# A change to a kernel

A Trainium2 kernel in raw Bass. Each change is traced through the code before it is run; then its result is given, and at the end why.

## The inputs

The reference program's inputs, by name, type and shape:

~~~text
x: float32 [128, 64, 384]
adj: float32 [128, 64, 64]
L0_gnn_Wl: float32 [2, 384, 384]
L0_gnn_bl: float32 [2, 384]
L0_gnn_Ws: float32 [2, 384, 384]
L0_gnn_bs: float32 [2, 384]
L0_gnn_Wr: float32 [2, 384, 384]
L0_gnn_br: float32 [2, 384]
L0_gnn_ln_w: float32 [2, 384]
L0_gnn_ln_b: float32 [2, 384]
L1_gnn_W_left: float32 [384, 384]
L1_gnn_b_left: float32 [384]
L1_gnn_W_self: float32 [384, 384]
L1_gnn_b_self: float32 [384]
L1_gnn_W_right: float32 [384, 384]
L1_gnn_b_right: float32 [384]
L1_gnn_gamma: float32 [384]
L1_gnn_beta: float32 [384]
~~~

## The kernel

This version passes the check below. Parts that the changes do not touch are left out, as marked.

~~~python
import concourse.bass as bass
from concourse import mybir
from contextlib import ExitStack
F32 = mybir.dt.float32
F32R = mybir.dt.float32r
ALU = mybir.AluOpType
ACT = mybir.ActivationFunctionType
AX = mybir.AxisListType
P = 128
NODES = 64
D = 384
CH = D // P
DX = D + 2
TILES = 64
PAIRS = TILES // 2
PHASES = 3
STEPS = PHASES * PAIRS
SCALE = float(D) ** -0.5
LN_EPS = 1e-5
GNN_EPS = 1e-12
GUARD = 1e-10
WARM_UP = 3
HI, LO = 0, 1
LEFT, RIGHT, SELF = 0, 1, 2
ROW_GAMMA, ROW_BETA, ROW_LEFT, ROW_RIGHT, ROW_SELF = range(5)
PIECES = 3 * CH
Q = 32
QUARTERS = P // Q
RUN = 2 * CH * Q
PASSES = ((HI, HI), (HI, LO), (LO, HI))
HALVES = (slice(0, NODES), slice(NODES, P))
class Step:
    def __init__(self, phase, half, parity):
        self.half, self.parity = half, parity
        self.n = 2 * half + parity
        self.phase = self.n // PAIRS if isinstance(half, int) else phase
        self.g = self.n - PAIRS * self.phase
        self.bounded = self.phase != 1
        self.normal = self.n - (PAIRS if self.phase == 2 else 0)
    def before_bounded(self):
        return self.normal if self.bounded else PAIRS
    def ahead(self, k):
        parity = self.parity + k
        return Step(self.phase, self.half + parity // 2, parity % 2)
    def exists(self):
        return not isinstance(self.n, int) or 0 <= self.n < STEPS
    def tile(self, k):
        return 2 * self.n + k
    def slot(self, k):
        return bass.ds(2 * self.g + k, 1)
def at_least(eng, sem, value):
    if not isinstance(value, int) or value > 0:
        eng.wait_ge(sem, value)
PIECES_IN = {1: 2, PAIRS - 4: 1, PAIRS - 3: 2, PAIRS - 2: 2, PAIRS - 1: 2}
def pieces_of(s):
    if not isinstance(s.n, int) or s.phase + 1 == PHASES or s.g not in PIECES_IN:
        return []
    first = sum(count for g, count in PIECES_IN.items() if g < s.g)
    return [(s.phase + 1, first + i) for i in range(PIECES_IN[s.g])]
# ... lines 60 to 67 left out
        for half in (last - 1, last):
            body(Step(phase, half, 0))
            body(Step(phase, half, 1))
def adj_gnn_program(nc, x, adj, weights, vectors, identity, triangles, out):
    x_pairs = x.rearrange("(g k p) d -> g p k d", k=2, p=P)
    out_pairs = out.rearrange("(g k p) d -> g p k d", k=2, p=P)
    squares = nc.dram_tensor("squares", (2, P, QUARTERS, RUN), F32, kind="Internal").ap()
    ctx = ExitStack()
    with ctx:
        def sb(name, shape, dt=F32):
            return ctx.enter_context(nc.sbuf_tensor(name, shape, dt))
        def bank(name):
            return ctx.enter_context(nc.psum_tensor(name, [P, 512], F32))
        def sem(name):
            return ctx.enter_context(nc.semaphore(name))
# ... lines 83 to 87 left out
        tri = sb("tri", [P, 5, NODES])
# ... lines 89 to 91 left out
        side_parts = sb("side_parts", [P, 2, 2, DX], F32R)
        score = sb("score", [P, 2, NODES])
        edge = sb("edge", [P, 2, NODES])
        cross = sb("cross", [P, 2, P], F32R)
        own_edge = sb("own_edge", [P, 2, NODES])
        edge_block = sb("edge_block", [P, 2, 2, P])
        attn_t = sb("attn_t", [P, 2, 2, 2, P], F32R)
        adj_in = sb("adj_in", [P, 2, NODES])
        context = sb("context", [P, 2, D])
        row_max = sb("row_max", [P, 2])
        total = sb("total", [P, 2, 2])
        diag = sb("diag", [P, 2, 2])
        den = sb("den", [P, 2])
# ... lines 105 to 115 left out
        minus_half, ln_eps, gate = scalars[:, 0:2], scalars[:, 2:4], scalars[:, 4:8]
        ident = ident_r[:, :].bitcast(F32)
        first_raw = rows[:, TILES - PIECES:TILES]
        side_bank = [[bank("left_bank0"), bank("left_bank1")], [bank("right_bank0"), bank("right_bank1")]]
        context_bank = [bank("context_bank0"), bank("context_bank1")]
        score_bank = bank("score_bank")
        edge_bank = bank("edge_bank")
        first_bank = [edge_bank, score_bank]
        scores4 = score_bank[:, :].rearrange("p (k a j) -> p k a j", k=2, a=2)
        source = nodes[:, :].rearrange("p (k d) -> p k d", k=2)
        source_blocks = nodes[:, :].rearrange("p (n q y) -> p q n y", q=QUARTERS, y=Q)
        moved = nodes[:, :].rearrange("p (a e) -> p a e", a=QUARTERS)
# ... lines 128 to 135 left out
        adj_arrived = sem("adj_arrived")
# ... lines 137 to 160 left out
        cross_turned = sem("cross_turned")
        score_summed = sem("score_summed")
        max_done = sem("max_done")
        shift_done = sem("shift_done")
        exp_done = sem("exp_done")
        edge_done = sem("edge_done")
        own_done = sem("own_done")
        diag_done = sem("diag_done")
        den_done = sem("den_done")
        den_sq_done = sem("den_sq_done")
        blocks_placed = sem("blocks_placed")
        edges_moved = sem("edges_moved")
        attn_hi = sem("attn_hi")
        attn_lo = sem("attn_lo")
        side_product = [sem("left_product"), sem("right_product")]
# ... lines 176 to 182 left out
        context_product = sem("context_product")
# ... lines 184 to 190 left out
        def vector_row(phase, v, extra=0):
            return vector_rows[:, phase % 2, v * D:(v + 1) * D + extra]
        def node_rows(s, part):
            return node_t[:, s.parity, :, :, part].rearrange("p k c (a r) -> p (k c) a r", r=Q)
        def piece_part(phase, i, part):
            return weight[:, phase % 2, i // CH, i % CH, part]
        block = ctx.enter_context(nc.Block())
        @block.sync
        def _(sp):
            def load_x(s):
                at_least(sp, in_stats_done, 2 * s.n - 2)
                sp.dma_start(rows[:, bass.ds(2 * s.g, 2), :],
                             x_pairs[bass.ds(s.g, 1)].rearrange("g p k d -> p (g k) d")).then_inc(x_in[s.parity], 16)
            def load_residual(s):
                at_least(sp, post_done, s.tile(0) - 2)
                sp.dma_start(rows[:, bass.ds(2 * s.g, 2), :],
                             x_pairs[bass.ds(s.g, 1)].rearrange("g p k d -> p (g k) d")).then_inc(residual_in[s.parity], 16)
            def load_adj(s):
                at_least(sp, edge_done, s.n)
                sp.dma_start(adj_in[:, :, :], adj[int(s.bounded), :, bass.ds(2 * s.g, 2), :]).then_inc(adj_arrived, 16)
            def load_piece(phase, i):
                n = (phase - 1) * PIECES + i
                at_least(sp, piece_lo, n - 1)
                sp.dma_start(piece[:, n % 2], weights[phase, i]).then_inc(piece_in[n % 2], 16)
            def load_bias_rows(phase):
                if phase > 1:
                    for side in (LEFT, RIGHT):
                        sp.wait_ge(side_seeded[side], 2 * PAIRS * (phase - 1))
                    sp.wait_ge(self_seeded, 2 * PAIRS * (phase - 1))
                sp.dma_start(vector_rows[:, phase % 2, ROW_LEFT * D:(ROW_SELF + 1) * D].rearrange("p (v d) -> p v d", d=D),
                             vectors[phase, ROW_LEFT:ROW_SELF + 1].partition_broadcast(P)).then_inc(bias_rows_in[phase % 2], 16)
            def load_norm_rows(phase):
                if phase > 1:
                    sp.wait_ge(post_done, 2 * PAIRS * (phase - 1))
                sp.dma_start(vector_rows[:, phase % 2, ROW_GAMMA * D:(ROW_BETA + 1) * D].rearrange("p (v d) -> p v d", d=D),
                             vectors[phase, ROW_GAMMA:ROW_BETA + 1].partition_broadcast(P)).then_inc(norm_rows_in[phase % 2], 16)
            def store(s):
                at_least(sp, post_done, s.tile(2))
                sp.dma_start(out_pairs[bass.ds(s.g, 1)].rearrange("g p k d -> p (g k) d"), rows[:, bass.ds(2 * s.g, 2), :])\
                  .then_inc(out_written[s.parity], 16)
            def write_squares(s):
                sp.dma_start(squares[s.parity], turned[:, :, :]).then_inc(squares_out, 16)
            def read_squares(s):
                for q in range(QUARTERS):
                    sp.dma_start(moved[q * Q:(q + 1) * Q], squares[s.parity].rearrange("(a y) q e -> q y a e", y=Q)[q])\
                      .then_inc(nodes_in, 16)
            def body(s):
                prev, nxt, after, third, fourth = s.ahead(-1), s.ahead(1), s.ahead(2), s.ahead(3), s.ahead(4)
                if fourth.exists() and fourth.phase == 0:
                    load_x(fourth)
                if nxt.exists():
                    load_adj(nxt)
                for phase, i in pieces_of(s):
                    load_piece(phase, i)
                if s.phase == 1:
                    load_residual(s)
                if isinstance(s.n, int) and s.g == PAIRS - 3 and s.phase + 1 < PHASES:
                    load_bias_rows(s.phase + 1)
                    load_norm_rows(s.phase + 1)
                if third.exists():
                    sp.wait_ge(nodes_turned, third.n - 1)
                elif after.exists():
                    sp.wait_ge(node_lo, after.n)
                    sp.wait_ge(squares_out, 16 * (after.n - 1))
                if after.exists():
                    read_squares(after)
                if third.exists():
                    write_squares(third)
                if prev.exists() and prev.phase == 2:
                    store(prev)
            def load_first(w):
                sp.dma_start(first_raw[:, w * CH:(w + 1) * CH], weights[0, w * CH:(w + 1) * CH].rearrange("c p e -> p c e"))\
                  .then_inc(first_in[w], 16)
            def load_first_bias(w):
                sp.dma_start(vector_row(0, ROW_LEFT + w), vectors[0, ROW_LEFT + w].partition_broadcast(P)).then_inc(first_bias_in[w], 16)
# ... lines 266 to 271 left out
            load_adj(Step(0, 0, 0))
            sp.dma_start(tri[:, :, :], triangles).then_inc(triangles_in, 16)
            load_first(SELF)
            load_first_bias(SELF)
# ... lines 276 to 282 left out
            for k in range(2):
                sp.wait_ge(post_done, final.tile(k) + 1)
                sp.dma_start(out_pairs[final.g, :, k], rows[:, 2 * final.g + k]).then_inc(out_written[final.parity], 16)
            sp.wait_ge(out_written[0], 16 * PAIRS // 2)
            sp.wait_ge(out_written[1], 16 * (PAIRS // 2 + 1))
        @block.tensor
        def _(pe):
            def transpose_first(s):
                at_least(pe, score_summed, 2 * s.n)
                for k in range(2):
                    pe.wait_ge(source_ready, s.tile(k) + 1)
                    for c in range(CH):
                        mm = nc.tensor.transpose(first_bank[k][:, c * P:(c + 1) * P], source[:, k, c * P:(c + 1) * P], ident)
                    mm.then_inc(first_moved, 1)
            def scores(s):
                pe.wait_ge(node_hi, s.n + 1)
                pe.wait_ge(node_lo, s.n + 1)
                at_least(pe, score_summed, 2 * s.n)
                for k in range(2):
                    for c in range(CH):
                        t = node_t[:, s.parity, k, c].rearrange("p a r -> p (a r)")
                        mm = nc.tensor.matmul(score_bank[:, k * 256:(k + 1) * 256], t[:, 0:P], t,
                                              start=(k == 0 and c == 0), stop=(c == CH - 1), skip_group_check=True)
                mm.then_inc(scored, 1)
            def turn_cross(s):
                pe.wait_ge(cross_copied, s.n + 1)
                for k in range(2):
                    mm = nc.tensor.matmul(score_bank[:, k * 256:k * 256 + P], cross[:, k], ident_r[:, :],
                                          start=False, stop=True, skip_group_check=True)
                mm.then_inc(cross_turned, 1)
            def edges_ready(s):
                pe.wait_ge(blocks_placed, s.n + 1)
                pe.wait_ge(attn_lo, s.n)
            def transpose_edges(s, k, ul):
                at = (2 * k + ul) * P
                mm = nc.tensor.transpose(edge_bank[:, at:at + P], edge_block[:, k, ul], ident)
                if (k, ul) == (1, 1):
                    mm.then_inc(edges_moved, 1)
            def project(s, k, w, bank, done, edges=False):
                for c in range(CH):
                    for a, b in PASSES:
                        mm = nc.tensor.matmul(bank[:, 0:D], node_t[:, s.parity, k, c, a], weight[:, s.phase % 2, w, c, b],
                                              start=False, stop=(c, a) == (CH - 1, LO), skip_group_check=True)
                        if (c, a) == (CH - 1, LO):
                            mm.then_inc(done, 1)
                        if edges and c < 2 and a == HI:
                            transpose_edges(s, c, b)
            def weights_split(s, k, w):
                if isinstance(s.n, int) and s.g == 0 and k == 0:
                    if s.phase == 0:
                        pe.wait_ge(first_lo[w], CH)
                    else:
                        pe.wait_ge(piece_lo, (s.phase - 1) * PIECES + (w + 1) * CH)
            def project_side(s, k, side, edges=False):
                pe.wait_ge(node_hi, s.n + 1)
                pe.wait_ge(node_lo, s.n + 1)
                pe.wait_ge(side_seeded[side], s.tile(k) + 1)
                weights_split(s, k, side)
                if edges:
                    edges_ready(s)
                project(s, k, side, side_bank[side][k], side_product[side], edges=edges)
            def project_self(s, k):
                pe.wait_ge(self_seeded, s.tile(k) + 1)
                weights_split(s, k, SELF)
                project(s, k, SELF, context_bank[k], self_product)
            def weigh(s, k):
                pe.wait_ge(attn_hi, s.n + 1)
                pe.wait_ge(attn_lo, s.n + 1)
                pe.wait_ge(self_scaled, s.tile(k) + 1)
                for side in (RIGHT, LEFT):
                    triangle = 1 - side if s.bounded else side
                    pe.wait_ge(side_hi[side], s.tile(k) + 1)
                    pe.wait_ge(side_lo[side], s.tile(k) + 1)
                    for a, b in PASSES:
                        mm = nc.tensor.matmul(context_bank[k][:, 0:DX], attn_t[:, a, k, triangle], side_parts[:, side, b],
                                              start=False, stop=(side == LEFT and a == LO), skip_group_check=True)
                mm.then_inc(context_product, 1)
            def body(s):
                prev, nxt = s.ahead(-1), s.ahead(1)
                project_side(s, 0, RIGHT)
                if prev.exists():
                    weigh(prev, 1)
                project_side(s, 0, LEFT, edges=not s.bounded)
                if isinstance(s.n, int) and s.n == 0:
                    transpose_first(nxt)
                project_self(s, 0)
                if nxt.exists():
                    scores(nxt)
                project_side(s, 1, RIGHT)
                if nxt.exists():
                    turn_cross(nxt)
                weigh(s, 0)
                project_side(s, 1, LEFT)
                project_self(s, 1)
            def open_bank(bank):
                return nc.tensor.matmul(bank[:, :], edge_block[:, 0, 0],
                                        edge_block[:, :, :, :].rearrange("p k u r -> p (k u r)"), start=True, stop=True)
            pe.wait_ge(consts_set, 1)
            for k in range(2):
                open_bank(side_bank[RIGHT][k])
                open_bank(side_bank[LEFT][k])
                mm = open_bank(context_bank[k])
            mm.then_inc(banks_open, 1)
            pe.wait_ge(ident_rounded, 1)
            start = Step(0, 0, 0)
            transpose_first(start)
# ... lines 389 to 394 left out
        def _(act):
            def fill_source(s, k):
                if isinstance(s.n, int) and s.n in (1, 2):
                    act.wait_ge(first_moved, 2 * s.n)
                elif isinstance(s.n, int) and s.n == 3:
                    act.wait_ge(nodes_turned, 1)
                elif not isinstance(s.n, int) or s.n > 3:
                    act.wait_ge(node_lo, s.n - 1)
                if s.phase == 1:
                    nc.scalar.activation(source[:, k:k + 1], rows[:, s.slot(k)], ACT.Relu).then_inc(source_ready, 1)
                else:
                    act.wait_ge(in_shift_done, s.normal + 1)
                    nc.scalar.activation(source[:, k:k + 1], rows[:, s.slot(k)], ACT.Relu, bias=in_shift[:, k:k + 1],
                                         scale=in_rstd[:, k:k + 1]).then_inc(source_ready, 1)
            def split_nodes(s):
                act.wait_ge(nodes_in, 16 * QUARTERS * (s.n - 1))
                nc.scalar.activation(node_rows(s, HI), moved_rows, ACT.Copy).then_inc(node_hi, 1)
            def split_first_nodes(s):
                for k in range(2):
                    act.wait_ge(first_moved, s.tile(k) + 1)
                    nc.scalar.activation(node_t[:, s.parity, k, :, HI], first_bank[k][:, 0:D].rearrange("p (c r) -> p c r", c=CH), ACT.Copy)\
                      .then_inc(first_rounded if k == 0 else node_hi, 1)
            def copy_cross(s):
                act.wait_ge(scored, s.n + 1)
                at_least(act, score_summed, 2 * s.n)
                nc.scalar.activation(cross[:, :, :], scores4[:, :, 1, :], ACT.Copy).then_inc(cross_copied, 1)
            def exponentials(s):
                if s.bounded:
                    act.wait_ge(score_summed, 2 * s.n + 2)
                else:
                    act.wait_ge(shift_done, s.n + 1 - PAIRS)
                at_least(act, den_done, s.tile(0) - 2)
                for k in range(2):
                    nc.scalar.activation(score[:, k], score[:, k], ACT.Exp, scale=SCALE,
                                         accum_out=total[:, s.parity, k:k + 1]).then_inc(exp_done, 1)
            def split_edges(s):
                if s.bounded:
                    act.wait_ge(blocks_placed, s.n + 1)
                    at_least(act, context_product, s.tile(0))
                    blocks = edge_block[:, :, :, :].rearrange("p k u r -> p (k u r)")
                else:
                    act.wait_ge(edges_moved, s.n + 1 - PAIRS)
                    blocks = edge_bank[:, :]
                nc.scalar.activation(attn_t[:, HI].rearrange("p k u r -> p (k u r)"), blocks, ACT.Copy).then_inc(attn_hi, 1)
            def bias_row_here(s, k, w):
                if isinstance(s.n, int) and s.g == 0 and k == 0:
                    act.wait_ge(first_bias_in[w] if s.phase == 0 else bias_rows_in[s.phase % 2], 16)
            def seed_side(s, k, side):
                bias_row_here(s, k, side)
                at_least(act, side_lo[side], s.tile(k) - 1)
                nc.scalar.activation(side_bank[side][k][:, 0:D], vector_row(s.phase, ROW_LEFT + side), ACT.Copy)\
                  .then_inc(side_seeded[side], 1)
            def split_side(s, k, side):
                act.wait_ge(side_product[side], s.tile(k) + 1)
                at_least(act, context_product, s.tile(k))
                nc.scalar.activation(side_parts[:, side, HI, 0:D], side_bank[side][k][:, 0:D], ACT.Copy).then_inc(side_hi[side], 1)
            def seed_self(s, k):
                bias_row_here(s, k, SELF)
                at_least(act, centred, s.tile(k) - 1)
                nc.scalar.activation(context_bank[k][:, 0:DX], vector_row(s.phase, ROW_SELF, 2), ACT.Copy)\
                  .then_inc(self_seeded, 1)
            def scale_self(s, k):
                act.wait_ge(self_product, s.tile(k) + 1)
                act.wait_ge(diag_done, s.n + 1)
                nc.scalar.activation(context_bank[k][:, 0:DX], context_bank[k][:, 0:DX], ACT.Identity,
                                     scale=diag[:, s.parity, k:k + 1]).then_inc(self_scaled, 1)
            def split_piece(phase, i):
                n = (phase - 1) * PIECES + i
                act.wait_ge(piece_in[n % 2], 16 * (n // 2 + 1))
                nc.scalar.activation(piece_part(phase, i, HI), piece[:, n % 2], ACT.Copy).then_inc(piece_hi, 1)
            def split_first(w):
                act.wait_ge(first_in[w], 16)
                for i in range(w * CH, (w + 1) * CH):
                    nc.scalar.activation(piece_part(0, i, HI), first_raw[:, i], ACT.Copy).then_inc(first_hi[w], 1)
            def first_step(s):
                nxt, second, third = s.ahead(1), s.ahead(2), s.ahead(3)
# ... lines 471 to 490 left out
            def body(s):
                if isinstance(s.n, int) and s.n == 0:
                    return first_step(s)
                nxt, third = s.ahead(1), s.ahead(3)
                pieces = pieces_of(s)
                if nxt.exists():
                    split_nodes(nxt)
                split_side(s, 0, RIGHT)
                seed_self(s, 0)
                if third.exists():
                    fill_source(third, 0)
                    fill_source(third, 1)
                if s.bounded:
                    split_edges(s)
                split_side(s, 0, LEFT)
                if not s.bounded:
                    split_edges(s)
                seed_side(s, 1, RIGHT)
                scale_self(s, 0)
                if nxt.exists():
                    copy_cross(nxt)
                seed_side(s, 1, LEFT)
                if len(pieces) > 0:
                    split_piece(*pieces[0])
                split_side(s, 1, RIGHT)
                seed_self(s, 1)
                if nxt.exists():
                    exponentials(nxt)
                    seed_side(nxt, 0, RIGHT)
                split_side(s, 1, LEFT)
                if len(pieces) > 1:
                    split_piece(*pieces[1])
                if nxt.exists():
                    seed_side(nxt, 0, LEFT)
                scale_self(s, 1)
            act.wait_ge(identity_in, 16)
            nc.scalar.activation(ident_r[:, :], context[:, 0, 0:P], ACT.Copy).then_inc(ident_rounded, 1)
            start = Step(0, 0, 0)
            fill_source(start, 0)
            fill_source(start, 1)
            split_first_nodes(start)
            act.wait_ge(banks_open, 1)
            seed_side(start, 0, RIGHT)
            split_first(RIGHT)
# ... lines 535 to 543 left out
        def _(dve):
            def input_stats(s, k):
                if s.phase == 0:
                    dve.wait_ge(x_in[s.parity], 16 * (s.half + 1))
                at_least(dve, in_rstd_done, s.normal)
                nc.vector.bn_stats(in_stats[:, k], rows[:, s.slot(k)]).then_inc(in_stats_raw, 1)
            def gather_input(s, k):
                dve.wait_ge(in_stats_raw, 2 * s.normal + k + 1)
                nc.vector.memset(gate[:, k:k + 1], 0.0)
                nc.vector.bn_aggr(in_moments[:, k], in_stats[:, k]).then_inc(in_stats_done, 1)
            def input_shift(s):
                dve.wait_ge(in_rstd_done, s.normal + 1)
                at_least(dve, source_ready, s.tile(0))
                nc.vector.scalar_tensor_tensor(in_shift[:, :], in_moments[:, :, 0], -1.0, in_rstd[:, :],
                                               ALU.mult, ALU.mult).then_inc(in_shift_done, 1)
            def turn_nodes(s):
                dve.wait_ge(source_ready, s.tile(2))
                at_least(dve, squares_out, 16 * (s.n - 2))
                nc.vector.transpose(turned[:, :, :], source_blocks).then_inc(nodes_turned, 1)
            def split_nodes(s):
                dve.wait_ge(node_hi, s.n + 1)
                nc.vector.tensor_tensor(node_rows(s, LO), moved_rows, node_rows(s, HI).bitcast(F32), ALU.subtract).then_inc(node_lo, 1)
            def split_first_nodes(s):
                for k in range(2):
# ... lines 568 to 571 left out
                    mm = nc.vector.tensor_tensor(node_t[:, s.parity, k, :, LO],
                                                 first_bank[k][:, 0:D].rearrange("p (c r) -> p c r", c=CH),
                                                 node_t[:, s.parity, k, :, HI].bitcast(F32), ALU.subtract)
                mm.then_inc(node_lo, 1)
            def sum_scores(s):
                dve.wait_ge(cross_turned, s.n + 1)
                for h, half in enumerate(HALVES):
                    nc.vector.tensor_tensor(score[half], scores4[half, :, 0, h * NODES:(h + 1) * NODES],
                                            cross[half, :, h * NODES:(h + 1) * NODES].bitcast(F32),
                                            ALU.add).then_inc(score_summed, 1)
            def row_maximum(s):
                dve.wait_ge(score_summed, 2 * s.n + 2)
                nc.vector.tensor_reduce(row_max[:, :], score[:, :, :], op=ALU.max, axis=AX.X).then_inc(max_done, 1)
            def shift_scores(s):
                dve.wait_ge(max_done, s.n + 1 - PAIRS)
                nc.vector.tensor_tensor(score[:, :, :], score[:, :, :],
                                        row_max[:, :].unsqueeze(2).to_broadcast([P, 2, NODES]),
                                        ALU.subtract).then_inc(shift_done, 1)
            def mask_edges(s):
                dve.wait_ge(exp_done, 2 * s.n + 2)
                dve.wait_ge(adj_arrived, 16 * (s.n + 1))
                at_least(dve, blocks_placed, s.n)
                at_least(dve, own_done, s.n)
                nc.vector.tensor_tensor(edge[:, :, :], score[:, :, :], adj_in[:, :, :], ALU.mult).then_inc(edge_done, 1)
            def denominator(s, k):
                dve.wait_ge(context_product, s.tile(k) + 1)
                dve.wait_ge(exp_done, 2 * s.n + 2)
                at_least(dve, den_sq_done, s.n)
                nc.vector.scalar_tensor_tensor(den[:, k:k + 1], total[:, s.parity, k:k + 1], GUARD, context_bank[k][:, D:D + 1],
                                               ALU.mult, ALU.add).then_inc(den_done, 1)
            def diagonal(s):
                dve.wait_ge(own_done, s.n + 1)
                nc.vector.tensor_reduce(diag[:, s.parity], own_edge[:, :, :], op=ALU.add, axis=AX.X).then_inc(diag_done, 1)
            def squared_denominator(s):
                dve.wait_ge(den_done, s.tile(2))
                at_least(dve, spread_done, s.n)
                nc.vector.tensor_tensor(den_sq[:, :], den[:, :], den[:, :], ALU.mult).then_inc(den_sq_done, 1)
            def split_first(w):
                for i in range(CH):
                    dve.wait_ge(first_hi[w], i + 1)
                    nc.vector.tensor_tensor(piece_part(0, w * CH + i, LO), first_raw[:, w * CH + i],
                                            piece_part(0, w * CH + i, HI).bitcast(F32), ALU.subtract).then_inc(first_lo[w], 1)
            def split_edges(s):
                dve.wait_ge(attn_hi, s.n + 1)
                blocks = edge_block[:, :, :, :].rearrange("p k u r -> p (k u r)") if s.bounded else edge_bank[:, :]
                nc.vector.tensor_tensor(attn_t[:, LO].rearrange("p k u r -> p (k u r)"), blocks,
                                        attn_t[:, HI].rearrange("p k u r -> p (k u r)").bitcast(F32),
                                        ALU.subtract).then_inc(attn_lo, 1)
            def split_side(s, k, side):
                dve.wait_ge(side_hi[side], s.tile(k) + 1)
                nc.vector.tensor_tensor(side_parts[:, side, LO, 0:D], side_bank[side][k][:, 0:D],
                                        side_parts[:, side, HI, 0:D].bitcast(F32), ALU.subtract).then_inc(side_lo[side], 1)
            def context_stats(s, k):
                dve.wait_ge(context_product, s.tile(k) + 1)
                nc.vector.bn_stats(stats[:, k], context_bank[k][:, 0:D]).then_inc(stats_done, 1)
            def gather_moments(s, k):
                dve.wait_ge(stats_done, s.tile(k) + 1)
                nc.vector.memset(gate[:, 2 + k:3 + k], 0.0)
                nc.vector.bn_aggr(moments[:, k], stats[:, k]).then_inc(moments_done, 1)
            def spreads(s):
                dve.wait_ge(moments_done, s.tile(2))
                dve.wait_ge(den_sq_done, s.n + 1)
                nc.vector.scalar_tensor_tensor(spread[:, :], den_sq[:, :], GNN_EPS, moments[:, :, 1],
                                               ALU.mult, ALU.add).then_inc(spread_done, 1)
            def centre(s, k):
                if isinstance(s.n, int) and s.g == 0:
                    dve.wait_ge(norm_rows_in[s.phase % 2], 16 * (s.phase // 2 + 1))
                dve.wait_ge(moments_done, s.tile(k) + 1)
                at_least(dve, post_done, s.tile(k) - 1)
                nc.vector.scalar_tensor_tensor(context[:, k], context_bank[k][:, 0:D], moments[:, k, 0:1],
                                               vector_row(s.phase, ROW_GAMMA),
                                               ALU.subtract, ALU.mult).then_inc(centred, 1)
            def norm(s, k):
                dve.wait_ge(rstd_done, s.n + 1)
                dve.wait_ge(centred, s.tile(k) + 1)
                to, done = (rows[:, s.slot(k)], post_done) if s.phase == 0 else (context[:, k:k + 1], normed)
                nc.vector.scalar_tensor_tensor(to, context[:, k:k + 1], rstd[:, k:k + 1],
                                               vector_row(s.phase, ROW_BETA).unsqueeze(1),
                                               ALU.mult, ALU.add).then_inc(done, 1)
            def residual(s, k):
                dve.wait_ge(normed, s.tile(k) + 1 - 2 * PAIRS)
                if s.phase == 1:
                    dve.wait_ge(residual_in[s.parity], 16 * (s.half + 1 - PAIRS // 2))
                nc.vector.scalar_tensor_tensor(rows[:, s.slot(k)], context[:, k:k + 1], 0.0, rows[:, s.slot(k)], ALU.max, ALU.add).then_inc(post_done, 1)
            def gather_stats(s):
                for k in range(2):
                    input_stats(s, k)
                    gather_input(s, k)
# ... lines 660 to 682 left out
            def body(s):
                if isinstance(s.n, int) and s.n == 0:
                    return first_step(s)
                prev, nxt, third, fourth = s.ahead(-1), s.ahead(1), s.ahead(3), s.ahead(4)
                diagonal(s)
                if nxt.exists():
                    split_nodes(nxt)
                if prev.exists():
                    context_stats(prev, 1)
                    denominator(prev, 1)
                split_side(s, 0, RIGHT)
                if prev.exists():
                    gather_moments(prev, 1)
                    squared_denominator(prev)
                    spreads(prev)
                if third.exists():
                    turn_nodes(third)
                split_side(s, 0, LEFT)
                split_edges(s)
                if prev.exists():
                    centre(prev, 1)
                if fourth.exists() and fourth.bounded:
                    input_stats(fourth, 0)
                    input_stats(fourth, 1)
                if prev.exists():
                    norm(prev, 0)
                if nxt.exists():
                    sum_scores(nxt)
                if nxt.exists() and not nxt.bounded:
                    row_maximum(nxt)
                    shift_scores(nxt)
                if fourth.exists() and fourth.bounded:
                    gather_input(fourth, 0)
                    gather_input(fourth, 1)
                if prev.exists() and prev.phase > 0:
                    residual(prev, 0)
                split_side(s, 1, RIGHT)
                if prev.exists():
                    norm(prev, 1)
                context_stats(s, 0)
                denominator(s, 0)
                if nxt.exists():
                    mask_edges(nxt)
                gather_moments(s, 0)
                if fourth.exists() and fourth.bounded:
                    input_shift(fourth)
                if prev.exists() and prev.phase > 0:
                    residual(prev, 1)
                centre(s, 0)
                split_side(s, 1, LEFT)
            start = Step(0, 0, 0)
            nc.vector.memset(edge_block[:, :, :, :], 0.0)
            nc.vector.memset(side_parts[:, :, HI, D:D + 1].bitcast(F32), 1.0)
            nc.vector.memset(side_parts[:, :, LO, D:D + 1].bitcast(F32), 0.0)
            nc.vector.memset(side_parts[:, :, :, D + 1:DX].bitcast(F32), 0.0)
            nc.vector.memset(vector_rows[:, :, 5 * D + 1:5 * D + 2], 0.0)
# ... lines 739 to 763 left out
        def _(pool):
            def input_rstd(s):
                pool.wait_ge(in_stats_done, 2 * s.normal + 2)
                at_least(pool, source_ready, s.tile(0))
                nc.gpsimd.tensor_tensor(in_spread[:, :], in_moments[:, :, 1], ln_eps[:, :], ALU.add).then_inc(in_spread_done, 1)
                pool.wait_ge(in_spread_done, s.normal + 1)
                nc.gpsimd.tensor_tensor(in_rstd[:, :], in_spread[:, :], minus_half[:, :], ALU.pow).then_inc(in_rstd_done, 1)
            def output_rstd(s):
                pool.wait_ge(spread_done, s.n + 1)
                nc.gpsimd.tensor_tensor(rstd[:, :], spread[:, :], minus_half[:, :], ALU.pow).then_inc(rstd_done, 1)
            def place_edges(s):
                pool.wait_ge(edge_done, s.n + 1)
                at_least(pool, diag_done, s.n)
                nc.gpsimd.tensor_tensor(own_edge[:, :, :], edge[:, :, :], tri[:, 4:5, :].to_broadcast([P, 2, NODES]), ALU.mult)\
                  .then_inc(own_done, 1)
                if s.ahead(-1).bounded:
                    at_least(pool, attn_lo, s.n)
                else:
                    pool.wait_ge(edges_moved, s.n - PAIRS)
                nc.gpsimd.tensor_tensor(edge_block[:, :, :, :].rearrange("p k u (h j) -> p k (u h) j", h=2),
                                        edge[:, :, :].unsqueeze(2).to_broadcast([P, 2, 4, NODES]),
                                        tri[:, 0:4, :].unsqueeze(1).to_broadcast([P, 2, 4, NODES]), ALU.mult).then_inc(blocks_placed, 1)
            def split_piece(phase, i):
                n = (phase - 1) * PIECES + i
                pool.wait_ge(piece_hi, n + 1)
                nc.gpsimd.tensor_tensor(piece_part(phase, i, LO), piece[:, n % 2], piece_part(phase, i, HI).bitcast(F32),
                                        ALU.subtract).then_inc(piece_lo, 1)
            def first_step(s):
                input_rstd(s.ahead(2))
                input_rstd(s.ahead(3))
                place_edges(s.ahead(1))
                input_rstd(s.ahead(4))
            def body(s):
                if isinstance(s.n, int) and s.n == 0:
                    return first_step(s)
                prev, nxt, fourth = s.ahead(-1), s.ahead(1), s.ahead(4)
                pieces = pieces_of(s)
                if prev.exists():
                    output_rstd(prev)
                if fourth.exists() and fourth.bounded:
                    input_rstd(fourth)
                if len(pieces) > 0:
                    split_piece(*pieces[0])
                if len(pieces) > 1:
                    split_piece(*pieces[1])
                if nxt.exists():
                    place_edges(nxt)
            pool.wait_ge(consts_set, 1)
            start = Step(0, 0, 0)
            input_rstd(start)
            input_rstd(start.ahead(1))
            pool.wait_ge(triangles_in, 16)
            place_edges(start)
            walk(pool, body)
            output_rstd(Step(2, STEPS // 2 - 1, 1))
def kernel(**inputs):
# ... lines 820 to 822 left out
    given = {name: np.asarray(value) for name, value in inputs.items()}
    def layer(kind, name):
        return [given["L0_gnn_" + kind[0]][0], given["L0_gnn_" + kind[0]][1], given["L1_gnn_" + kind[1]]][name]
# ... lines 826 to 831 left out
    triangles = [np.stack(t, axis=1) for t in ([below.T, empty, below, empty, own], [empty, below.T, empty, below, own])]
    arrays = {
        "x": np.ascontiguousarray(given["x"].reshape(TILES * P, D)),
        "adj": np.ascontiguousarray(np.stack([given["adj"], given["adj"].transpose(0, 2, 1)])
                                    .reshape(2, TILES, P, NODES).transpose(0, 2, 1, 3)),
        "weights": np.ascontiguousarray(np.stack([np.stack([m.T.reshape(CH, P, D) for m in ms]) for ms in matrices])
                                        .reshape(PHASES, 3 * CH, P, D)),
        "vectors": np.ascontiguousarray(np.stack([np.stack(r) for r in rows])),
# ... lines 840 to 843 left out
    aps = [nc.dram_tensor(name, a.shape, mybir.dt.from_np(a.dtype), kind="ExternalInput").ap() for name, a in arrays.items()]
    out = nc.dram_tensor("out", (TILES * P, D), F32, kind="ExternalOutput").ap()
# ... lines 846 to 849 left out
~~~

## The check

Each version is built for the chip and then run in the instruction-level simulator with its race detector on. The run must end, and the outputs must be finite and agree with the reference within bounds. A version can fail by a data race, a semaphore race, a deadlock, NaN or inf, wrong values, a read of memory that it has not written, or a refusal by the build. The simulator fills memory that was never written with NaN and refuses most reads of bytes that still belong to an earlier tile. The race detector takes semaphore waits and drains, with what follows from them, as order. Queue order serves between TensorE's matmuls and transposes, except in the row-tile case below; on another engine it does not order a compute instruction's write after an earlier compute instruction's read, whatever the distance. It also counts as data races, when nothing orders them, two engines on one PSUM bank and 32-partition quadrant, reads included; two matmuls from different row tiles of one tiling mode into one bank and quadrant; and two Pool instructions in which different Q7 cores both read or both write the same 16 partitions, the cores being counted from each operand's start partition. A wait on an engine's compute instruction covers its earlier compute instructions. Most reads of SBUF or PSUM bytes last written under another tensor's name are refused, padding included.

## Change 1, to the kernel above

~~~diff
--- before.py
+++ after.py
@@ -98,7 +98,10 @@
         attn_t = sb("attn_t", [P, 2, 2, 2, P], F32R)
         adj_in = sb("adj_in", [P, 2, NODES])
         context = sb("context", [P, 2, D])
-        row_max = sb("row_max", [P, 2])
+        row_max = sb("row_max", [P, 2], F32R)
+        max_bias = sb("max_bias", [P, 2])
+        max_diag = sb("max_diag", [P, 2, NODES], F32R)
+        same_graph = sb("same_graph", [P, P], F32R)
         total = sb("total", [P, 2, 2])
         diag = sb("diag", [P, 2, 2])
         den = sb("den", [P, 2])
@@ -121,6 +124,8 @@
         score_bank = bank("score_bank")
         edge_bank = bank("edge_bank")
         first_bank = [edge_bank, score_bank]
+        max_rows = edge_bank[:, 0:2 * NODES].rearrange("p (k i) -> p k i", k=2)
+        score_copy = cross[:, :, 0:NODES]
         scores4 = score_bank[:, :].rearrange("p (k a j) -> p k a j", k=2, a=2)
         source = nodes[:, :].rearrange("p (k d) -> p k d", k=2)
         source_blocks = nodes[:, :].rearrange("p (n q y) -> p q n y", q=QUARTERS, y=Q)
@@ -161,6 +166,10 @@
         cross_turned = sem("cross_turned")
         score_summed = sem("score_summed")
         max_done = sem("max_done")
+        max_placed = sem("max_placed")
+        max_bias_done = sem("max_bias_done")
+        max_spread = sem("max_spread")
+        total_done = sem("total_done")
         shift_done = sem("shift_done")
         exp_done = sem("exp_done")
         edge_done = sem("edge_done")
@@ -169,7 +178,6 @@
         den_done = sem("den_done")
         den_sq_done = sem("den_sq_done")
         blocks_placed = sem("blocks_placed")
-        edges_moved = sem("edges_moved")
         attn_hi = sem("attn_hi")
         attn_lo = sem("attn_lo")
         side_product = [sem("left_product"), sem("right_product")]
@@ -207,7 +215,7 @@
                              x_pairs[bass.ds(s.g, 1)].rearrange("g p k d -> p (g k) d")).then_inc(residual_in[s.parity], 16)
             def load_adj(s):
                 at_least(sp, edge_done, s.n)
-                sp.dma_start(adj_in[:, :, :], adj[int(s.bounded), :, bass.ds(2 * s.g, 2), :]).then_inc(adj_arrived, 16)
+                sp.dma_start(adj_in[:, :, :], adj[:, bass.ds(2 * s.g, 2), :]).then_inc(adj_arrived, 16)
             def load_piece(phase, i):
                 n = (phase - 1) * PIECES + i
                 at_least(sp, piece_lo, n - 1)
@@ -310,37 +318,31 @@
                     mm = nc.tensor.matmul(score_bank[:, k * 256:k * 256 + P], cross[:, k], ident_r[:, :],
                                           start=False, stop=True, skip_group_check=True)
                 mm.then_inc(cross_turned, 1)
-            def edges_ready(s):
-                pe.wait_ge(blocks_placed, s.n + 1)
-                pe.wait_ge(attn_lo, s.n)
-            def transpose_edges(s, k, ul):
-                at = (2 * k + ul) * P
-                mm = nc.tensor.transpose(edge_bank[:, at:at + P], edge_block[:, k, ul], ident)
-                if (k, ul) == (1, 1):
-                    mm.then_inc(edges_moved, 1)
-            def project(s, k, w, bank, done, edges=False):
+            def spread_max(s):
+                pe.wait_ge(max_placed, s.n + 1 - PAIRS)
+                nc.tensor.matmul(edge_bank[:, 0:2 * NODES], same_graph[:, :], max_diag[:, :, :].rearrange("p k i -> p (k i)"),
+                                 start=True, stop=True).then_inc(max_spread, 1)
+            def project(s, k, w, bank, done, within=None):
                 for c in range(CH):
+                    if c == CH - 1 and within is not None:
+                        within()
                     for a, b in PASSES:
                         mm = nc.tensor.matmul(bank[:, 0:D], node_t[:, s.parity, k, c, a], weight[:, s.phase % 2, w, c, b],
                                               start=False, stop=(c, a) == (CH - 1, LO), skip_group_check=True)
                         if (c, a) == (CH - 1, LO):
                             mm.then_inc(done, 1)
-                        if edges and c < 2 and a == HI:
-                            transpose_edges(s, c, b)
             def weights_split(s, k, w):
                 if isinstance(s.n, int) and s.g == 0 and k == 0:
                     if s.phase == 0:
                         pe.wait_ge(first_lo[w], CH)
                     else:
                         pe.wait_ge(piece_lo, (s.phase - 1) * PIECES + (w + 1) * CH)
-            def project_side(s, k, side, edges=False):
+            def project_side(s, k, side, within=None):
                 pe.wait_ge(node_hi, s.n + 1)
                 pe.wait_ge(node_lo, s.n + 1)
                 pe.wait_ge(side_seeded[side], s.tile(k) + 1)
                 weights_split(s, k, side)
-                if edges:
-                    edges_ready(s)
-                project(s, k, side, side_bank[side][k], side_product[side], edges=edges)
+                project(s, k, side, side_bank[side][k], side_product[side], within=within)
             def project_self(s, k):
                 pe.wait_ge(self_seeded, s.tile(k) + 1)
                 weights_split(s, k, SELF)
@@ -350,11 +352,10 @@
                 pe.wait_ge(attn_lo, s.n + 1)
                 pe.wait_ge(self_scaled, s.tile(k) + 1)
                 for side in (RIGHT, LEFT):
-                    triangle = 1 - side if s.bounded else side
                     pe.wait_ge(side_hi[side], s.tile(k) + 1)
                     pe.wait_ge(side_lo[side], s.tile(k) + 1)
                     for a, b in PASSES:
-                        mm = nc.tensor.matmul(context_bank[k][:, 0:DX], attn_t[:, a, k, triangle], side_parts[:, side, b],
+                        mm = nc.tensor.matmul(context_bank[k][:, 0:DX], attn_t[:, a, k, 1 - side], side_parts[:, side, b],
                                               start=False, stop=(side == LEFT and a == LO), skip_group_check=True)
                 mm.then_inc(context_product, 1)
             def body(s):
@@ -362,7 +363,7 @@
                 project_side(s, 0, RIGHT)
                 if prev.exists():
                     weigh(prev, 1)
-                project_side(s, 0, LEFT, edges=not s.bounded)
+                project_side(s, 0, LEFT)
                 if isinstance(s.n, int) and s.n == 0:
                     transpose_first(nxt)
                 project_self(s, 0)
@@ -372,7 +373,7 @@
                 if nxt.exists():
                     turn_cross(nxt)
                 weigh(s, 0)
-                project_side(s, 1, LEFT)
+                project_side(s, 1, LEFT, within=(lambda: spread_max(nxt)) if nxt.exists() and not nxt.bounded else None)
                 project_self(s, 1)
             def open_bank(bank):
                 return nc.tensor.matmul(bank[:, :], edge_block[:, 0, 0],
@@ -418,24 +419,27 @@
                 act.wait_ge(scored, s.n + 1)
                 at_least(act, score_summed, 2 * s.n)
                 nc.scalar.activation(cross[:, :, :], scores4[:, :, 1, :], ACT.Copy).then_inc(cross_copied, 1)
+            def totals(s):
+                act.wait_ge(max_bias_done, s.n + 1 - PAIRS)
+                act.wait_ge(den_done, s.tile(0) - 2)
+                for k in range(2):
+                    nc.scalar.activation(score_copy[:, k], score[:, k], ACT.Exp, bias=max_bias[:, k:k + 1], scale=SCALE,
+                                         accum_out=total[:, s.parity, k:k + 1]).then_inc(total_done, 1)
             def exponentials(s):
-                if s.bounded:
-                    act.wait_ge(score_summed, 2 * s.n + 2)
-                else:
+                if not s.bounded:
                     act.wait_ge(shift_done, s.n + 1 - PAIRS)
+                    nc.scalar.activation(score[:, :, :], score[:, :, :], ACT.Exp, scale=SCALE).then_inc(exp_done, 2)
+                    return
+                act.wait_ge(score_summed, 2 * s.n + 2)
                 at_least(act, den_done, s.tile(0) - 2)
                 for k in range(2):
                     nc.scalar.activation(score[:, k], score[:, k], ACT.Exp, scale=SCALE,
                                          accum_out=total[:, s.parity, k:k + 1]).then_inc(exp_done, 1)
             def split_edges(s):
-                if s.bounded:
-                    act.wait_ge(blocks_placed, s.n + 1)
-                    at_least(act, context_product, s.tile(0))
-                    blocks = edge_block[:, :, :, :].rearrange("p k u r -> p (k u r)")
-                else:
-                    act.wait_ge(edges_moved, s.n + 1 - PAIRS)
-                    blocks = edge_bank[:, :]
-                nc.scalar.activation(attn_t[:, HI].rearrange("p k u r -> p (k u r)"), blocks, ACT.Copy).then_inc(attn_hi, 1)
+                act.wait_ge(blocks_placed, s.n + 1)
+                at_least(act, context_product, s.tile(0))
+                nc.scalar.activation(attn_t[:, HI].rearrange("p k u r -> p (k u r)"), edge_block[:, :, :, :].rearrange("p k u r -> p (k u r)"),
+                                     ACT.Copy).then_inc(attn_hi, 1)
             def bias_row_here(s, k, w):
                 if isinstance(s.n, int) and s.g == 0 and k == 0:
                     act.wait_ge(first_bias_in[w] if s.phase == 0 else bias_rows_in[s.phase % 2], 16)
@@ -514,10 +518,15 @@
                     split_piece(*pieces[0])
                 split_side(s, 1, RIGHT)
                 seed_self(s, 1)
-                if nxt.exists():
+                if nxt.exists() and nxt.bounded:
                     exponentials(nxt)
+                if nxt.exists() and not nxt.bounded:
+                    totals(nxt)
+                if nxt.exists():
                     seed_side(nxt, 0, RIGHT)
                 split_side(s, 1, LEFT)
+                if nxt.exists() and not nxt.bounded:
+                    exponentials(nxt)
                 if len(pieces) > 1:
                     split_piece(*pieces[1])
                 if nxt.exists():
@@ -582,11 +591,16 @@
             def row_maximum(s):
                 dve.wait_ge(score_summed, 2 * s.n + 2)
                 nc.vector.tensor_reduce(row_max[:, :], score[:, :, :], op=ALU.max, axis=AX.X).then_inc(max_done, 1)
+            def place_max(s):
+                dve.wait_ge(max_done, s.n + 1 - PAIRS)
+                nc.vector.tensor_tensor(max_diag[:, :, :], tri[:, 4:5, :].to_broadcast([P, 2, NODES]),
+                                        row_max[:, :].bitcast(F32).unsqueeze(2).to_broadcast([P, 2, NODES]), ALU.mult).then_inc(max_placed, 1)
+                nc.vector.scalar_tensor_tensor(max_bias[:, :], row_max[:, :].bitcast(F32), 2 * SCALE, minus_half[:, :],
+                                               ALU.mult, ALU.mult).then_inc(max_bias_done, 1)
             def shift_scores(s):
-                dve.wait_ge(max_done, s.n + 1 - PAIRS)
-                nc.vector.tensor_tensor(score[:, :, :], score[:, :, :],
-                                        row_max[:, :].unsqueeze(2).to_broadcast([P, 2, NODES]),
-                                        ALU.subtract).then_inc(shift_done, 1)
+                dve.wait_ge(max_spread, s.n + 1 - PAIRS)
+                dve.wait_ge(total_done, 2 * (s.n + 1 - PAIRS))
+                nc.vector.tensor_tensor(score[:, :, :], score[:, :, :], max_rows, ALU.subtract).then_inc(shift_done, 1)
             def mask_edges(s):
                 dve.wait_ge(exp_done, 2 * s.n + 2)
                 dve.wait_ge(adj_arrived, 16 * (s.n + 1))
@@ -613,8 +627,8 @@
                                             piece_part(0, w * CH + i, HI).bitcast(F32), ALU.subtract).then_inc(first_lo[w], 1)
             def split_edges(s):
                 dve.wait_ge(attn_hi, s.n + 1)
-                blocks = edge_block[:, :, :, :].rearrange("p k u r -> p (k u r)") if s.bounded else edge_bank[:, :]
-                nc.vector.tensor_tensor(attn_t[:, LO].rearrange("p k u r -> p (k u r)"), blocks,
+                nc.vector.tensor_tensor(attn_t[:, LO].rearrange("p k u r -> p (k u r)"),
+                                        edge_block[:, :, :, :].rearrange("p k u r -> p (k u r)"),
                                         attn_t[:, HI].rearrange("p k u r -> p (k u r)").bitcast(F32),
                                         ALU.subtract).then_inc(attn_lo, 1)
             def split_side(s, k, side):
@@ -710,7 +724,7 @@
                     sum_scores(nxt)
                 if nxt.exists() and not nxt.bounded:
                     row_maximum(nxt)
-                    shift_scores(nxt)
+                    place_max(nxt)
                 if fourth.exists() and fourth.bounded:
                     gather_input(fourth, 0)
                     gather_input(fourth, 1)
@@ -721,17 +735,24 @@
                     norm(prev, 1)
                 context_stats(s, 0)
                 denominator(s, 0)
-                if nxt.exists():
+                if nxt.exists() and nxt.bounded:
                     mask_edges(nxt)
                 gather_moments(s, 0)
                 if fourth.exists() and fourth.bounded:
                     input_shift(fourth)
+                if nxt.exists() and not nxt.bounded:
+                    shift_scores(nxt)
                 if prev.exists() and prev.phase > 0:
                     residual(prev, 1)
                 centre(s, 0)
+                if nxt.exists() and not nxt.bounded:
+                    mask_edges(nxt)
                 split_side(s, 1, LEFT)
             start = Step(0, 0, 0)
             nc.vector.memset(edge_block[:, :, :, :], 0.0)
+            nc.vector.memset(same_graph[:, :].bitcast(F32), 0.0)
+            for half in HALVES:
+                nc.vector.memset(same_graph[half, half].bitcast(F32), 1.0)
             nc.vector.memset(side_parts[:, :, HI, D:D + 1].bitcast(F32), 1.0)
             nc.vector.memset(side_parts[:, :, LO, D:D + 1].bitcast(F32), 0.0)
             nc.vector.memset(side_parts[:, :, :, D + 1:DX].bitcast(F32), 0.0)
@@ -776,10 +797,7 @@
                 at_least(pool, diag_done, s.n)
                 nc.gpsimd.tensor_tensor(own_edge[:, :, :], edge[:, :, :], tri[:, 4:5, :].to_broadcast([P, 2, NODES]), ALU.mult)\
                   .then_inc(own_done, 1)
-                if s.ahead(-1).bounded:
-                    at_least(pool, attn_lo, s.n)
-                else:
-                    pool.wait_ge(edges_moved, s.n - PAIRS)
+                at_least(pool, attn_lo, s.n)
                 nc.gpsimd.tensor_tensor(edge_block[:, :, :, :].rearrange("p k u (h j) -> p k (u h) j", h=2),
                                         edge[:, :, :].unsqueeze(2).to_broadcast([P, 2, 4, NODES]),
                                         tri[:, 0:4, :].unsqueeze(1).to_broadcast([P, 2, 4, NODES]), ALU.mult).then_inc(blocks_placed, 1)
@@ -832,8 +850,7 @@
     triangles = [np.stack(t, axis=1) for t in ([below.T, empty, below, empty, own], [empty, below.T, empty, below, own])]
     arrays = {
         "x": np.ascontiguousarray(given["x"].reshape(TILES * P, D)),
-        "adj": np.ascontiguousarray(np.stack([given["adj"], given["adj"].transpose(0, 2, 1)])
-                                    .reshape(2, TILES, P, NODES).transpose(0, 2, 1, 3)),
+        "adj": np.ascontiguousarray(given["adj"].transpose(0, 2, 1).reshape(TILES, P, NODES).transpose(1, 0, 2)),
         "weights": np.ascontiguousarray(np.stack([np.stack([m.T.reshape(CH, P, D) for m in ms]) for ms in matrices])
                                         .reshape(PHASES, 3 * CH, P, D)),
         "vectors": np.ascontiguousarray(np.stack([np.stack(r) for r in rows])),
~~~

### Trace

1. The diff, in order.
 - SBUF: `row_max` becomes F32R; new `max_bias` [P,2], `max_diag` [P,2,64] F32R, `same_graph` [P,P] F32R. Views: `max_rows` of `edge_bank`, `score_copy` of `cross`.
 - Semaphores: `max_placed`, `max_bias_done`, `max_spread`, `total_done` added; `edges_moved` removed.
 - sync: one transposed `adj` copy.
 - tensor: edge transposes removed; `spread_max` enters the last third of `project_side(s, 1, LEFT)`; `weigh` always uses `1 - side`.
 - scalar: `totals` added; the unbounded `exponentials` is one instruction with increment 2, placed later; `split_edges` always reads `edge_block`.
 - vector: `place_max` added, `shift_scores` and `mask_edges` moved, three memsets on `same_graph`.
 - gpsimd: the branch in `place_edges` is replaced by the wait on `attn_lo` alone. Host: `adj` is [P, TILES, NODES].

2. Algebra of phase 1. Partition j, column i must hold exp(SCALE*(S_ij - max_i)). `same_graph` is block diagonal and `max_diag[q,k,i]` is `row_max[q,k]` where q mod 64 = i, assuming `own` is that diagonal. The product therefore gives max_i in every partition of the same graph. S is symmetric up to rounding, so the column maximum bounds the exponent near 0. `max_bias` = row_max * 2*SCALE * (-0.5) = -SCALE*row_max, with the same rounded maximum, so `total` and the edges share one shift. The edges are born transposed, so `1 - side` and adj transposed match the bounded phases.

3. Shapes. Host: `transpose(0,2,1).reshape(64,128,64).transpose(1,0,2)` gives [128,64,64]; `adj[:, bass.ds(2g,2), :]` is [128,2,64], equal to `adj_in` and to the old index-1 half. `max_rows` is [P,2,64] inside one bank, and the moving operand has 128 columns.

4. Operand rules. `shift_scores` takes one PSUM input, and all new SBUF operands start at partition 0 except the half memset at 64. Pool receives no PSUM. Both operands of `spread_max` are F32R; `same_graph` is filled through `bitcast(F32)` with 0.0 and 1.0, exact values, and `max_diag` is written as F32R. `tensor_reduce` now writes F32R with op max: could this be refused as low-precision accumulation? A maximum sums nothing and the type is 4 bytes wide, so no printed line makes a refusal follow.

5. Counts at the first unbounded step, s=31, nxt=32. `row_maximum(32)` waits `score_summed` >= 66 and raises `max_done` to 1. `place_max` waits 1 and raises `max_placed` and `max_bias_done` to 1. PE waits `max_placed` >= 1 and raises `max_spread` to 1. ACT `totals` waits `max_bias_done` >= 1 and `den_done` >= 62, the denominators of step 30. `total_done` reaches 2 and `shift_scores` waits 2. `exp_done` goes from 64 to 66, and `mask_edges(32)` waits 66. At step 63 the values are 32, 32, 32, 64 and 128; step 64 is bounded and continues at 129 and 130.

6. Is the increment of 2 legal? The Trainium skill says compute semaphores increment by 1, in the context of DMA needing 16. No printed builder line refuses 2, and every waiter asks for the even total, so no wait can be met halfway. A small risk remains.

7. Deadlock in body(31). ACT: `totals(32)` needs DVE `place_max(32)`, which needs `cross_turned`, which PE raises before `weigh(31,0)`. ACT then `split_side(31,1,LEFT)` needs the PE product, which needs `max_placed`, already available. DVE before `shift_scores` needs `context_product` from `weigh(31,0)`, issued before `spread_max`. `exponentials(32)` needs `shift_done`; DVE `mask_edges(32)` needs `exp_done`; ACT reaches it without `split_side(31,1,LEFT)` of DVE, since its `seed_side(32,0,RIGHT)` asks only for 63 RIGHT lows, from tile 62. No cycle. Step 48 has the same order.

8. `cross` is reused by `totals(n)`. PE's read ends at `cross_turned` and DVE's at `score_summed`; `max_bias_done` follows both. The next `copy_cross(n+1)` comes after ACT waited `shift_done`, which follows `total_done`. Ordered.

9. `score`: `row_maximum` reads it, then `shift_scores` writes on the same engine. `max_spread` follows `max_placed`, which follows the `max_done` wait, so a semaphore orders it. ACT's read in `totals` ends before `total_done`, and its own in-place write waits `shift_done`. `sum_scores(n+1)` follows `mask_edges(n)` through `edge_done`, `blocks_placed`, `attn_hi`, awaited by DVE's `split_edges(n)`.

10. `row_max`, `max_diag` and `max_bias` rewritten at n+1. DVE's `shift_scores(n)` waited `max_spread` (PE read, and `place_max` behind it) and `total_done` (ACT read, with `max_bias_done` behind it). Each rewrite is ordered.

11. `edge_bank`. `spread_max(n+1)` overwrites what `shift_scores(n)` read: `max_placed` for n+1 is raised by a later DVE instruction, and its wait covers the earlier read. Its last earlier user is `first_bank` at steps 0 and 1. No other engine touches the bank meanwhile.

12. Removed waits. `edges_moved` guarded `edge_block` against PE's read; that read is gone. ACT and DVE now read the block, and `at_least(pool, attn_lo, s.n)` covers both, since `attn_lo` waits `attn_hi`. The `attn_t` rewrite waits `context_product` >= 2n, both weighs of the previous step. `total` for step n overwrites n-2 after `den_done` >= 2n-2.

13. Start-up. `memset(same_graph, 0.0)` is followed directly by `memset(same_graph[half, half], 1.0)` on DVE, overlapping write after write with no wait. Does that race? The stated check denies queue order to a write after an earlier read; these are two writes and no read. The skill calls VectorE strict FIFO and says the next operation waits for the pipe to empty, though not as a visibility fence. The order very probably holds, but this is the least guarded pair. PE's read comes 31 steps later, long after the DVE waits that follow `consts_set`.

14. Space, with left-out shapes inferred from use: rows 98304, weight 55296, vector_rows 15376, node_t 12288, side_parts 6176, nodes, turned and piece 9216, context 3072, attn_t 4096, edge_block 2048, cross 1024, score, edge, own_edge and adj_in 2048, tri 1280, ident 512: 210736. The new buffers add 1032, giving 211768, and the small statistics perhaps 300 to 700. The limit is about 208 KiB, so it fits narrowly; the declarations left out prevent an exact sum.

15. `first_step` and `walk` are partly left out; steps 0 and 1 are bounded and their called helpers keep their meaning.

16. Weighing. Counts, data flow and algebra close. The riskiest new data access is `score_copy` over `cross`, closed by `act.wait_ge(max_bias_done, s.n + 1 - PAIRS)`. Residual risks are, in order, the overlapping memsets, SBUF space, and the F32R maximum or the increment of 2 at build. The forecast is a pass.

Verdict before the run: it passes the check (chance of passing: 75 in 100).

### Result

The version failed with a data race.

~~~text
RaceCondition: Single-core race (core 0)
WRITE(same_graph) without proper synchronization with prior op WRITE(same_graph) which is DVE instruction #2, but this WRITE is only synchronized with DVE instructions through #0.
Prior Instruction I-4770 : DVE Memset out=[dt.float32@same_graph_set:[[128, 128], [1, 128]]] mode=Const constant=0 
Current Instruction I-4771 : DVE Memset out=[dt.float32@same_graph_set:[[128, 64], [1, 64]]] mode=Const constant=1065353216 
~~~

## Trying a fix

Step 13 names this pair. The zero memset on all 128 columns of `same_graph` is DVE instruction #2 (I-4770); I-4771 writes its first 64-by-64 block, synchronized only through #0. The repair needs disjoint writes, so no wait is required.

~~~diff
--- before.py
+++ after.py
@@ -751,6 +751,6 @@
             start = Step(0, 0, 0)
             nc.vector.memset(edge_block[:, :, :, :], 0.0)
-            nc.vector.memset(same_graph[:, :].bitcast(F32), 0.0)
-            for half in HALVES:
+            for half, other in zip(HALVES, HALVES[::-1]):
+                nc.vector.memset(same_graph[half, other].bitcast(F32), 0.0)
                 nc.vector.memset(same_graph[half, half].bitcast(F32), 1.0)
             nc.vector.memset(side_parts[:, :, HI, D:D + 1].bitcast(F32), 1.0)
~~~

Four memsets now fill the four 64-by-64 blocks of `same_graph` once each, so no byte is written twice and the matrix is unchanged. There is one more DVE instruction, still before the later waits, and no new space or semaphore count. The first race ended the run early, so a fault in phase 1 could still be hidden, but the recounted waits on `score`, `cross` and `edge_bank` close. A pass is likely. Chance of passing: 86 in 100.

The patched version passed the check.

The run confirms that four disjoint memsets satisfy the check and that no second fault lay behind the first; the patched version was not run on a chip. The patch cures the fault by removing the double write. Disjoint writes were one repair and not the only one: a drain, or a wait that covers the zero memset, before the memsets of ones would also have given the order that the check asks for. The patch adds no wait, leaves `same_graph` with the same contents for `spread_max`, and gives up no part of the change, at the price of one more start-up memset. The printed start-up code shows no other overlapping fill.

## Why change 1 failed

The deciding rule comes from the check: on VectorE only waits and drains, with what follows from them, count as order. Before the change there was no `same_graph`, and the printed start-up memsets wrote separate bytes.

Whether a chip would be harmed is not settled. The Trainium skill's VectorE page says an operation that is not held starts earlier, and reports stale same-engine reads after writes; neither point by itself shows which of two writes lands last. If the zeros landed last, `spread_max` would lose its ones (not run).

The trace in hindsight. Step 13 found the exact pair and closed it wrongly. It wrote "these are two writes and no read" and "The order very probably holds". The check's sentence about a write after an earlier read was treated as if everything outside it were ordered. Strict FIFO was taken for completion order, although the same step admitted that the pipe flush is no visibility fence. The passing start-up memsets on `side_parts` take separate columns and parts, so nothing there supported an overlapping fill.

The later DVE waits and PE's late read, also cited there, concern the consumer and do not order the two writers.

Steps 4 and 6 left the F32R maximum and the increment of 2 as build risks, and step 14 the SBUF space; the patched version keeps all three and passed. The byte sum in step 14 recounts correctly at 210736 + 1032 = 211768. The counts in step 5 also hold.

To carry over. When a change fills a buffer and then overwrites part of it on one engine other than TensorE, look for a drain, or a wait that covers the first write, before the second, because adjacency in the queue does not count as order in this check.
